# A change to a kernel

A Trainium2 kernel in raw Bass. Each change is traced through the code before it is run; then its result is given, and at the end why.

## The inputs

From the reference program:

~~~python
kernel_name = 'mk_sandwich_d1_jaxref_r4_9a8496'
~~~

The reference program's inputs, by name, type and shape:

~~~text
L0_attn_u: float32 [2, 2048, 256]
L0_attn_in_proj_w: float32 [1024, 256]
L0_attn_out_proj_w: float32 [256, 512]
L0_attn_fwd_conv_w: float32 [512, 1, 4]
L0_attn_fwd_conv_b: float32 [512]
L0_attn_fwd_x_proj_w: float32 [96, 512]
L0_attn_fwd_dt_w: float32 [512, 64]
L0_attn_fwd_dt_b: float32 [512]
L0_attn_fwd_A_log: float32 [512, 16]
L0_attn_fwd_D: float32 [512]
L0_attn_bwd_conv_w: float32 [512, 1, 4]
L0_attn_bwd_conv_b: float32 [512]
L0_attn_bwd_x_proj_w: float32 [96, 512]
L0_attn_bwd_dt_w: float32 [512, 64]
L0_attn_bwd_dt_b: float32 [512]
L0_attn_bwd_A_log: float32 [512, 16]
L0_attn_bwd_D: float32 [512]
L0_ffn_ln1_g: float32 [256]
L0_ffn_ln1_b: float32 [256]
L0_ffn_Wqkv: float32 [256, 768]
L0_ffn_Wproj: float32 [256, 256]
L0_ffn_ln2_g: float32 [256]
L0_ffn_ln2_b: float32 [256]
L0_ffn_Wgate: float32 [256, 8]
L0_ffn_W1: float32 [8, 256, 1024]
L0_ffn_b1: float32 [8, 1024]
L0_ffn_W2: float32 [8, 1024, 256]
L0_ffn_b2: float32 [8, 256]
~~~

## The kernel

This version passes the check below. Parts that the changes do not touch are left out, as marked.

~~~python
from contextlib import ExitStack
import concourse.bass as bass
from concourse import mybir
ACT = mybir.ActivationFunctionType
ALU = mybir.AluOpType
AX_X = mybir.AxisListType.X
F32 = mybir.dt.float32
BF16 = mybir.dt.bfloat16
I32 = mybir.dt.int32
U32 = mybir.dt.uint32
P = 128
B, L, D = 2, 2048, 256
NTOK = B * L
DI = 512
DT = DI // P
NS = 16
TAPS = 4
HALO = TAPS - 1
# ... lines 19 to 24 stand in the diff
KD = D // P
H, HD = 16, 16
E, CAP, FF = 8, 1024, 1024
EPS = 1e-5
# ... lines 29 to 32 left out
class Stage:
# ... lines 34 to 48 left out
    def sb(self, name, shape, dt=F32):
        return self.memory.enter_context(self.nc.sbuf_tensor(f"{self.name}_{name}", shape, dt))
    def ps(self, name, shape, dt=F32):
        return self.memory.enter_context(self.nc.psum_tensor(f"{self.name}_{name}", shape, dt))
    def sems(self, *names):
        made = [self.memory.enter_context(self.nc.semaphore(f"{self.name}_{n}")) for n in names]
        self.used += made
        return made
# ... lines 57 to 60 left out
def make_constants(nc, st):
    k = {
        "ident": st.sb("ident", [P, P]),
# ... lines 64 to 69 left out
        "passed": st.sems("passed")[0],
    }
    with Stage(nc, "const") as s:
        (filled, shaped) = s.sems("filled", "shaped")
        block = s.block()
        @block.gpsimd
        def _(pool):
            pool.memset(k["ident"][:, :], 0.0).then_inc(filled, 1)
# ... lines 78 to 92 left out
def hold(eng, k):
    eng.sem_inc(k["passed"], 1)
def ch_view(ap):
    return ap.rearrange("b (m p) l -> b p m l", p=P)
def tok_view(ap):
    return ap.rearrange("(b c j p) d -> b c p j d", b=B, c=NC, p=P)
def project_inputs(nc, k, u, in_wT, xin, sz, exp_in):
    with Stage(nc, "proj") as s:
# ... lines 101 to 112 left out
        turn = [s.ps(f"turn{i}", [P, C]) for i in range(KD)]
        mmx = [s.ps(f"mmx{i}", [P, C]) for i in range(2)]
        mmz = [s.ps(f"mmz{i}", [P, C]) for i in range(2)]
        loaded_x = s.pool_dma_sems("loaded_x0", "loaded_x1")
        stored_x = s.sems("stored_x0", "stored_x1")
        stored_z = s.sems("stored_z0", "stored_z1")
        (loaded_w, stats_done, mv_done, log_done, rstd_done, xn_done, turned, h_act, h_dve,
         x_mm, z_mm, x_out, z_out, zeroed, pads, clears) = s.sems(
# ... lines 121 to 123 left out
        xview, xinv, szv = tok_view(u), ch_view(xin), tok_view(sz)
        block = s.block()
        @block.sync
        def _(sp):
            sp.dma_start(w[:, :, :], in_wT.rearrange("(k p) m -> p k m", p=P)).then_inc(loaded_w, 16)
            sp.wait_ge(zeroed, 2)
            for b in range(B):
                sp.dma_start(xinv[b, :, :, 0:HALO], zeros[:, :, :]).then_inc(pads, 16)
                sp.dma_start(xinv[b, :, :, HALO + L:], zeros[:, :, :]).then_inc(pads, 16)
# ... lines 133 to 147 left out
        def _(pool):
            pool.memset(zeros[:, :, :], 0.0).then_inc(zeroed, 1)
            pool.memset(cleared[:, :], 0.0).then_inc(zeroed, 1)
            with pool.Fori(0, B) as b:
                for c in range(NC):
# ... lines 153 to 155 left out
                    pool.dma_start(xt[c % 2][:, :, :], xview[b, c]).then_inc(loaded_x[c % 2], 16)
            pool.wait_ge(xn_done, B * NC + 1)
            pool.dma_start(xt[0][:, :, :], xview[0, 0]).then_inc(loaded_x[0], 16)
        @block.vector
        def _(dve):
# ... lines 161 to 164 left out
            def normalize(i, n, nth):
                x = xt[i]
                dve.wait_ge(loaded_x[i], nth * 16 + 16)
# ... lines 168 to 181 left out
            def copy_turned(i, n):
# ... lines 183 to 185 left out
                dve.tensor_copy(hT[i][:, 1, :], turn[1][:, :]).then_inc(h_dve, 1)
# ... lines 187 to 199 left out
        def _(act):
# ... lines 201 to 203 left out
            def serve_ln(n):
                act.preload_act_table_set(EXP_AND_LN)
                act.wait_ge(mv_done, n + 1)
                act.activation(rstd[:, :], mv[:, :, 1], ACT.Ln, bias=k["eps"][:, :]).then_inc(log_done, 1)
                act.wait_ge(log_done, n + 1)
                act.activation(rstd[:, :], rstd[:, :], ACT.Exp, scale=-0.5).then_inc(rstd_done, 1)
            def copy_turned(i, n):
# ... lines 211 to 213 left out
                act.activation(hT[i][:, 0, :], turn[0][:, :], ACT.Copy).then_inc(h_act, 1)
# ... lines 215 to 227 left out
        def _(pe):
# ... lines 229 to 242 left out
            with pe.Fori(0, B) as b:
                for c in range(NC):
# ... lines 245 to 247 left out
                    for m in range(DT):
# ... lines 249 to 255 left out
                        pe.wait_ge(z_out, t * DT + m + 1 + 2 * DT - 2)
                        for q in range(KD):
                            last = pe.matmul(mmz[m % 2][:, :], h[:, q, m * P:(m + 1) * P], w[:, q, DI:],
                                             start=q == 0, stop=q == KD - 1)
# ... lines 260 to 269 stand in the diff
        an = s.sb("an", [P, 2, DT, NS])
        wp = s.sb("wp", [P, 2, DT, PROJ])
        wrk = s.sb("wrk", [RANK, 2, DI])
        xc = [s.sb(f"xc{i}", [P, DT, C]) for i in range(2)]
        dt = [s.sb(f"dt{i}", [P, DT, C]) for i in range(2)]
        dtx = s.sb("dtx", [P, DT, C])
        dtxT = [s.sb(f"dtxT{i}", [P, JT, DI]) for i in range(2)]
        ee = s.sb("ee", [P, DT, C])
# ... lines 278 to 284 stand in the diff
        hC = [s.sb(f"hC{i}", [P, DT, C]) for i in range(2)]
        state = s.sb("state", [P, 2, NS, DT])
        acc = s.ps("acc", [P, JT, DI])
# ... lines 288 to 293 stand in the diff
            "loaded_w", "diags", "a_raw", "a_ready", "fr_mm", "fr_out", "silu_ok", "e_ok", "u_ok", "v_ok", "d_ok",
            "ln_ok", "dt_ok", "front_ok", "stored_c", "bd_ok", "bx_mm", "da_ok", "h_ok", "hc_ok", "saved", "zeroed",
            "acc_ok", "skip_ok", "y_out", "y_stored")
# ... lines 297 to 310 stand in the diff
                back += 1
            return j - back + 1 + HELD_H
        def all_units(eng, body):
            with eng.Fori(0, B) as b:
                for c in range(NC):
                    for d in range(2):
                        body(b, c, d, (b * NC + c) * 2 + d)
        @block.sync
        def _(sp):
# ... lines 320 to 348 stand in the diff
                pool.memset(hC[i][:, :, :], 0.0).then_inc(hc_ok, HELD_HC // 2)
            pool.sem_inc(saved, HELD_SAVED)
            def front_relu_and_e(d, g):
                pool.wait_ge(e_ok, g + 1)
                pool.tensor_tensor(dt[d][:, :, :], dt[d][:, :, :], ee[:, :, :], ALU.add).then_inc(v_ok, 1)
            front_relu_and_e(0, 0)
            with pool.Fori(0, B) as b:
                pool.wait_ge(saved, b * (2 * NC * NS) + HELD_SAVED)
                hold(pool, k)
                pool.memset(state[:, :, :, :], 0.0).then_inc(zeroed, 1)
                for c in range(NC):
                    for d in range(2):
                        f = (b * NC + c) * 2 + d
                        for n in range(NS):
                            q = f * NS + n
                            h, rows = hh[n % 2], cbc[n // GROUP % 2][:, n % GROUP, :]
                            edge = C - 1 if d == 0 else 0
                            if n % GROUP == 0:
                                pool.wait_ge(loaded_c[n // GROUP % 2], f * 32 + (n // GROUP // 2) * 16 + 16)
                            for half in range(2):
                                ms = slice(2 * half, 2 * half + 2)
                                pool.wait_ge(h_ok, q * DT + 2 * half + 2 + HELD_H)
                                if half:
                                    hold(pool, k)
                                    pool.tensor_copy(state[:, d, n, :], h[:, :, edge]).then_inc(saved, 1)
                                pool.wait_ge(acc_ok, q * DT + 2 * half + 2)
# ... lines 375 to 381 stand in the diff
            def conv_out(d, f, m, group):
                if m == 0 and not (isinstance(f, int) and f < 2):
                    act.wait_ge(skip_ok, f - 1)
                    act.wait_ge(front_ok, f - 1)
                act.wait_ge(fr_mm, group + 1)
                act.activation(xc[d][:, m, :], fr[:, :], ACT.Identity, bias=cb[:, d, m:m + 1]).then_inc(fr_out, 1)
            def silu(d, f, group):
                act.wait_ge(fr_out, group + 1)
                act.activation(xc[d][:, :, :], xc[d][:, :, :], ACT.Silu).then_inc(silu_ok, 1)
                act.preload_act_table_set(EXP_AND_LN)
            def proj_out(f, group):
                if not (isinstance(f, int) and f == 0):
                    act.wait_ge(stored_c, f * 16)
                act.wait_ge(fr_mm, group + 1)
                act.activation(pr[:, :], fr[0:PROJ, :], ACT.Copy).then_inc(fr_out, 1)
            def bt_out(d, group):
                act.wait_ge(fr_mm, group + 1)
                act.activation(bt[d][:, :, :], fr[:, 0:JT * 2 * NS].rearrange("p (j n) -> p j n", j=JT), ACT.Copy
                               ).then_inc(fr_out, 1)
# ... lines 401 to 409 stand in the diff
            def front_one_plus(f):
                act.wait_ge(e_ok, f + 1)
                act.wait_ge(y_stored, f * 16 + 16)
                act.activation(uu[:, :, :], ee[:, :, :], ACT.Identity, bias=k["one"][:, :]).then_inc(u_ok, 1)
# ... lines 414 to 429 stand in the diff
                js = slice(2 * half, 2 * half + 2)
                if half == 0:
                    act.wait_ge(acc_ok, f * SUB + LAG)
                    act.wait_ge(d_ok, f + 1)
                act.activation(uu[:, js, :], acc[:, js, :], ACT.Copy).then_inc(y_out, 1)
# ... lines 435 to 439 left out
            for m in range(DT):
                conv_out(0, 0, m, m)
            silu(0, 0, 3)
            proj_out(0, 4)
            bt_out(0, 5)
            for m in range(DT):
                dt_out(0, 0, m, 6 + m)
# ... lines 447 to 454 stand in the diff
            act.wait_ge(dt_ok, 1)
            for m in range(DT):
                decay(0, 0, 0, m)
            act.wait_ge(fr_out, 14)
            spread_b(0, 0)
            def unit(b, c, d, f):
                o, g, first = 1 - d, f + 1, f * FR_ALL + FR_BEGIN
                def middle(n):
                    if n == 2:
                        for half in range(2):
                            evacuate(f, half)
                    if n == 3:
# ... lines 467 to 482 stand in the diff
                    if n == 0:
                        silu(o, g, first - 1)
                    if n == 3:
# ... lines 486 to 513 stand in the diff
                        act.wait_ge(dt_ok, g + 1)
                    for m in range(DT):
                        decay(dn, q + 1, at, m)
                    tail(n)
# ... lines 518 to 521 left out
            act.wait_ge(y_stored, 16 * (UNITS + 2))
        @block.vector
        def _(dve):
            dve.wait_ge(loaded_w, 16 * NW)
# ... lines 526 to 535 stand in the diff
            dve.tensor_scalar(an[:, :, :, :], an[:, :, :, :], -1.0, None, ALU.mult).then_inc(a_ready, 1)
            def softplus_low(d, f):
                dve.wait_ge(u_ok, f + 1)
                dve.wait_ge(v_ok, f + 1)
                dve.scalar_tensor_tensor(out=ee[:, :, :], in0=uu[:, :, :], scalar=-1.0, in1=dt[d][:, :, :],
                                         op0=ALU.add, op1=ALU.subtract).then_inc(d_ok, 1)
            def softplus(d, f):
                dve.wait_ge(ln_ok, f + 1)
                dve.wait_ge(d_ok, f + 1)
                dve.scalar_tensor_tensor(out=dt[d][:, :, :], in0=dtx[:, :, :], scalar=0.0, in1=ee[:, :, :],
                                         op0=ALU.max, op1=ALU.subtract).then_inc(dt_ok, 1)
# ... lines 547 to 555 stand in the diff
                dve.wait_ge(bx_mm, f * SUB + j + 1 + HELD_BX)
                dve.wait_ge(da_ok, f * SUB + j + 1)
                if m == 0:
                    dve.wait_ge(saved, q + 1)
                if m % 2 == 0:
                    dve.wait_ge(hc_ok, q * 2 + m // 2 + HELD_HC - 3)
                r = slice(None) if d == 0 else slice(None, None, -1)
                dve.tensor_tensor_scan(hh[n % 2][:, m, r], dA[n % 2][:, m, r], bx[bank(j)][:, r],
# ... lines 564 to 578 stand in the diff
        def _(pe):
# ... lines 580 to 597 stand in the diff
                        pe.wait_ge(silu_ok, f + 1)
                        pe.wait_ge(fr_out, group)
                    last = pe.matmul(fr[0:PROJ, :], wp[:, d, m, :], xc[d][:, m, :], start=m == 0, stop=m == DT - 1)
                    if m == DT - 1:
                        last.then_inc(fr_mm, 1)
            def turn_bc(group):
                pe.wait_ge(fr_out, group)
                hold(pe, k)
                for j in range(JT):
                    last = pe.transpose(fr[:, j * 2 * NS:(j + 1) * 2 * NS], pr[RANK:PROJ, j * P:(j + 1) * P],
                                        k["ident"][RANK:PROJ, RANK:PROJ])
                last.then_inc(fr_mm, 1)
            def dt_of(d, m, group):
                pe.wait_ge(fr_out, group)
                pe.matmul(fr[:, :], wrk[:, d, m * P:(m + 1) * P], pr[0:RANK, :], start=True, stop=True
                          ).then_inc(fr_mm, 1)
            def turn_dtx(f, j, group):
                if j == 0:
                    pe.wait_ge(front_ok, f + 1)
                pe.wait_ge(fr_out, group)
                for m in range(DT):
# ... lines 619 to 625 stand in the diff
                dt_of(0, m, 6 + m)
# ... lines 627 to 640 stand in the diff
                n, m = a // DT, a % DT
                pe.wait_ge(hc_ok, f * (2 * NS) + 2 * n + m // 2 + 1 + HELD_HC)
                if a == 0:
                    pe.wait_ge(y_out, f * 2 + 2)
                for j in range(JT):
                    last = pe.matmul(acc[:, j, m * P:(m + 1) * P], hC[n % 2][:, m, j * P:(j + 1) * P],
                                     k["ident"][:, :], start=a == 0, stop=False, is_transpose=True,
                                     skip_group_check=True)
                last.then_inc(acc_ok, 1)
            def skip(d, j):
                for m in range(DT):
                    last = pe.matmul(acc[:, j, m * P:(m + 1) * P], xc[d][:, m, j * P:(j + 1) * P],
                                     ddiag[:, d, m, :], start=False, stop=False, skip_group_check=True)
                if j == JT - 1:
                    last.then_inc(skip_ok, 1)
            FIRST = 11
            adds = {j: [j - LAG] for j in range(SUB) if not LAG <= j < 2 * FIRST - LAG}
            for j in range(FIRST, 2 * FIRST - LAG):
# ... lines 659 to 688 stand in the diff
                add(UNITS, a)
def scan_layouts(i):
    import numpy as np
    def both(name, lay):
        return np.ascontiguousarray(np.stack([lay(np.asarray(i[f"{d}_{name}"])) for d in ("fwd", "bwd")], 1))
    def vec(a):
# ... lines 695 to 702 stand in the diff
        "dtb": both("dt_b", vec),
        "alog": both("A_log", lambda a: rows(a.T)),
        "dskip": both("D", vec),
    }
def mix_and_qkv(nc, k, y, sz, u, out_wT, g1, b1, wqkv, rope, x1, xf, qk, va):
    with Stage(nc, "mix") as s:
        yf = [s.sb(f"yf{i}", [P, JT, DI]) for i in range(2)]
        yb = [s.sb(f"yb{i}", [P, JT, DI]) for i in range(2)]
        z = [s.sb(f"z{i}", [P, JT, DI]) for i in range(2)]
        ut = [s.sb(f"ut{i}", [P, JT, D]) for i in range(2)]
        tab = s.sb("tab", [P, 2, NC, JT, 2, HD // 2])
        gated = s.sb("gated", [P, JT, DI])
# ... lines 715 to 732 left out
        turn = [s.ps(f"turn{i}", [P, C]) for i in range(2)]
# ... lines 734 to 737 left out
        loaded = s.sems("loaded0", "loaded1")
        stored_v = s.pool_dma_sems("stored_v0", "stored_v1")
        stored_h = s.sems(*[f"stored_h{i}" for i in range(H // 4)])
        (loaded_w, summed, gated_ok, g_turned, g_out, o_mm, st_ok, mv_ok, log_ok, rstd_ok, n_ok, x1_ok, h_ok,
         h_turned, h_out, qk_mm, v_mm, rc_ok, rot_ok, hi_ok, rest_ok, mid_ok, lo_ok, spread, v_out, hd_turned,
         hd_out, ones_ok, x1_read) = s.sems(
# ... lines 744 to 776 left out
        def _(pool):
# ... lines 778 to 782 left out
            def gate(i, n):
                pool.wait_ge(summed, n + 1)
                pool.wait_ge(g_turned, n * DT)
                pool.tensor_tensor(gated[:, :, :], yf[i][:, :, :], z[i][:, :, :], ALU.mult).then_inc(gated_ok, 1)
# ... lines 787 to 822 left out
        def _(dve):
# ... lines 824 to 841 left out
            def add_up(i, n, nth):
                dve.wait_ge(loaded[i], nth * 64 + 64)
                dve.tensor_tensor(yf[i][:, :, :], yf[i][:, :, :], yb[i][:, :, :], ALU.add).then_inc(summed, 1)
# ... lines 845 to 847 left out
            def make_x1(i, n):
                dve.wait_ge(stored_x1, n * 16)
                normalize(x1t, po, 0, n * 3)
                dve.tensor_tensor(x1t[:, :, :], x1t[:, :, :], ut[i][:, :, :], ALU.add).then_inc(x1_ok, 1)
# ... lines 852 to 877 left out
            def chunk(b, c, t):
                i, nth = c % 2, b * HB + c // 2
                for j in range(JT):
# ... lines 881 to 895 left out
                    dve.wait_ge(hd_turned, t * H)
# ... lines 897 to 907 left out
        def _(act):
# ... lines 909 to 911 left out
            def store_heads(b, c, t, g):
                act.wait_ge(hd_out, t * H + 4 * g + 5)
# ... lines 914 to 917 left out
            def gated_copy(n, m):
                act.wait_ge(g_turned, n * DT + m + 1)
                act.wait_ge(o_mm, n)
                act.activation(gT[:, m, :], turn[m % 2][:, :], ACT.Copy).then_inc(g_out, 1)
            def rstd_of(which, n):
                act.wait_ge(mv_ok, n * 3 + which + 1)
                act.activation(rstd[:, which, :], mv[:, which, :, 1], ACT.Ln, bias=k["eps"][:, :]).then_inc(log_ok, 1)
                act.wait_ge(log_ok, n * 3 + which + 1)
                act.activation(rstd[:, which, :], rstd[:, which, :], ACT.Exp, scale=-0.5).then_inc(rstd_ok, 1)
            def h_copies(n):
                act.wait_ge(v_mm, n * JT)
                for m in range(KD):
                    act.wait_ge(h_turned, n * KD + m + 1)
                    act.activation(hT[:, m, :], turn[m % 2][:, :], ACT.Copy).then_inc(h_out, 1)
            def spread_parts(j, q):
# ... lines 933 to 939 left out
                act.activation(pt[:, 1, :, 4, :], pt[:, 1, :, 3, :], ACT.Copy).then_inc(spread, 1)
# ... lines 941 to 945 left out
            def chunk(b, c, t):
# ... lines 947 to 960 left out
                for h in range(H):
                    g = h // 4
                    act.wait_ge(hd_turned, t * H + h + 1)
                    if h % 4 == 0:
                        act.wait_ge(stored_h[g], t * 32)
                    act.activation(heads[g][:, h % 4, :, :], ph[h % 2][:, :, :], ACT.Copy).then_inc(hd_out, 1)
# ... lines 967 to 976 left out
        def _(pe):
# ... lines 978 to 1008 left out
            def chunk(b, c, t):
# ... lines 1010 to 1029 left out
                for h in range(H):
                    pe.wait_ge(hd_out, t * H + h)
# ... lines 1032 to 1051 left out
def attend(nc, k, qk, va, pick_heads, attnT):
    KT = L // P
    QUAD = C // P
# ... lines 1055 to 1063 left out
    first = [units[shares[st]:shares[st + 1]] for st in range(N2)]
# ... lines 1065 to 1070 left out
    SETS = 4
    with Stage(nc, "attend") as s:
# ... lines 1073 to 1077 left out
        diag = [s.sb(f"diag{i}", [P, QUAD, C]) for i in range(2)]
        pick = s.sb("pick", [P, 2, 64])
# ... lines 1080 to 1093 left out
        loaded = s.sems(*[f"loaded{i}" for i in range(SETS)])
        (loaded_v, loaded_pick, mx_ok, ones_ok, filled, v_ok, s1_mm, s1_read, m_ok, hi_ok, mr_ok, mid_ok, lo_ok, m_turned,
         m_rows, m_in, s2_mm, s2_read, pv_ok, pv_out, added, lden_ok, rden_ok, out_ok) = s.sems(
# ... lines 1097 to 1103 left out
        def prob_buffer(st):
            qc, quad, _ = second[st]
            if quad == qc:
                return diag[qc % 2]
            return full[(qc * (qc - 1) // 2 + quad) % 2]
        def quads_back(st):
            own = prob_buffer(st)
            back = 1
            while prob_buffer((st - 2 * back) % N2) is not own:
                back += 1
            return back
# ... lines 1115 to 1121 stand in the diff
        @block.sync
        def _(sp):
            sp.dma_start(pick[:, :, :], pick_heads).then_inc(loaded_pick, 16)
            sp.dma_start(vall[:, :, :], vav).then_inc(loaded_v, 16)
# ... lines 1126 to 1129 left out
            def head(b, hp, i, n, nth, j, turn):
                load((qk[b, hp * 2 + i, 0], qk[b, hp * 2 + i, 1]), j, n)
            heads(sp, head)
            for j in range(2):
                load((qk[0, j, 0], qk[0, j, 1]), j, B * H + j)
        @block.gpsimd
        def _(pool):
# ... lines 1137 to 1139 left out
            for i in range(2):
                pool.memset(diag[i][:, :, :], 0.0).then_inc(filled, 1)
# ... lines 1142 to 1149 left out
            pool.wait_ge(stored, 16 * B * H // 2)
        @block.vector
        def _(dve):
# ... lines 1153 to 1165 left out
            def split_max(n1):
# ... lines 1167 to 1171 left out
                dve.tensor_scalar(mparts[:, 0, :], m[:, :], -1.0, None, ALU.mult).then_inc(hi_ok, 1)
# ... lines 1173 to 1188 left out
            def normalize(nth, qc):
# ... lines 1190 to 1192 left out
                dve.tensor_tensor(out[:, qc, :], px[0:32, :], rden[:, :], ALU.mult).then_inc(out_ok, 1)
# ... lines 1194 to 1210 left out
        def _(act):
# ... lines 1212 to 1221 left out
            def evacuate(i, n, nth, qc):
                act.wait_ge(pv_ok, (n + 1) * NQ + (ends[qc] + 1) // 2)
                act.wait_ge(added, nth * NC)
                act.activation(sums[i][:, qc, :], pv[:, :], ACT.Copy).then_inc(pv_out, 1)
# ... lines 1226 to 1232 left out
            def head(b, hp, i, n, nth, j, turn):
                for st, (qc, quad, half) in enumerate(second):
# ... lines 1235 to 1237 left out
                    act.wait_ge(s2_mm, (n + SETS - 1) * N2 + st + 1)
# ... lines 1239 to 1255 left out
            act.wait_ge(m_in, (B * H + 2) * 48)
        @block.tensor
        def _(pe):
            pe.sem_inc(s2_mm, (SETS - 1) * N2)
# ... lines 1260 to 1312 left out
            def add(nth, qc):
# ... lines 1314 to 1346 left out
def head_picks():
    import numpy as np
    pick = np.zeros((4, 32, 2, 64), np.float32)
# ... lines 1350 to 1354 left out
def route(nc, k, attnT, xf, wproj, g2, b2, wgate, expert_iota, x3, exp_in, slots, gates):
    with Stage(nc, "route") as s:
        at = [s.sb(f"at{i}", [P, KD, C]) for i in range(2)]
# ... lines 1358 to 1388 left out
        turn = [s.ps(f"turn{i}", [P, C]) for i in range(KD)]
        pg = s.ps("pg", [P, JT, E])
        pc = s.ps("pc", [P, JT + 1, E])
        loaded = s.sems("loaded0", "loaded1")
        sent = s.pool_dma_sems(*[f"sent{i}" for i in range(NC)])
        (stored_x3,) = s.sems("stored_x3")
        (loaded_w, tri0, tri_ok, base_ok, o_mm, x3_ok, st_ok, mv_ok, log_ok, rstd_ok, n_ok, h_ok,
         h_turned, h_out_a, h_out_d, g_mm, max_ok, sub_ok, ex_ok, sum_ok, rec_ok, gt_ok, top_ok, topi_ok,
         chosen_ok, hot_ok, mask_ok, c_mm, rank_ok, prod_ok, place_ok, over_ok, based, slot_ok, send_ok) = s.sems(
# ... lines 1398 to 1411 left out
        def _(sp):
# ... lines 1413 to 1417 left out
            def load(b, c, t, i, nth, nth_n):
                sp.wait_ge(x3_ok, t + 1)
                sp.dma_start(at[i][:, :, :], atv[b, :, :, c * C:(c + 1) * C]).then_inc(loaded[i], 16)
# ... lines 1421 to 1443 left out
        def _(dve):
# ... lines 1445 to 1447 left out
            def make_x3(i, n):
                dve.wait_ge(o_mm, n + 1)
                dve.wait_ge(stored_x3, n * 16)
                dve.tensor_tensor(x3t[:, :, :], po[:, :, :], xt[i][:, :, :], ALU.add).then_inc(x3_ok, 1)
# ... lines 1452 to 1612 left out
def run_experts(nc, k, exp_in, w1, b1, w2, b2, exp_out):
    ST = CAP // P
    CH = CAP // C
    FT = FF // P
    with Stage(nc, "experts") as s:
# ... lines 1618 to 1625 left out
        turn = [s.ps(f"turn{i}", [P, C]) for i in range(KD * CH)]
        ph = [s.ps(f"ph{i}", [P, C]) for i in range(2)]
        py = [s.ps(f"py{i}", [P, D]) for i in range(2)]
# ... lines 1629 to 1718 left out
def combine(nc, k, exp_out, slots, gates, x3, x1, out):
    with Stage(nc, "combine") as s:
        idx = k["offsets"]
        gt = [s.sb(f"gt{i}", [P, JT, 2]) for i in range(2)]
        rows = [s.sb(f"rows{i}", [P, JT, 2, D]) for i in range(2)]
# ... lines 1724 to 1813 left out
def sandwich_block(nc, a, out):
    def scratch(name, shape, dt=F32):
        return nc.dram_tensor(f"scratch_{name}", shape, dt, kind="Internal").ap()
    xin = scratch("xin", (B, DI, L + 2 * HALO))
    sz = scratch("sz", (NTOK, DI))
    y = scratch("y", (2 * B * NC + 1, P, JT, DI))
    crows = scratch("crows", (2, NS, C))
# ... lines 1821 to 1870 left out
~~~

## The check

Each version is built for the chip and then run in the instruction-level simulator with its race detector on. The run must end, and the outputs must be finite and agree with the reference within bounds. A version can fail by a data race, a semaphore race, a deadlock, NaN or inf, wrong values, a read of memory that it has not written, or a refusal by the build. The simulator fills memory that was never written with NaN and refuses most reads of bytes that still belong to an earlier tile. The race detector takes semaphore waits and drains, with what follows from them, as order. Queue order serves between TensorE's matmuls and transposes, except in the row-tile case below; on another engine it does not order a compute instruction's write after an earlier compute instruction's read, whatever the distance. It also counts as data races, when nothing orders them, two engines on one PSUM bank and 32-partition quadrant, reads included; two matmuls from different row tiles of one tiling mode into one bank and quadrant; and two Pool instructions in which different Q7 cores both read or both write the same 16 partitions, the cores being counted from each operand's start partition. A wait on an engine's compute instruction covers its earlier compute instructions. Most reads of SBUF or PSUM bytes last written under another tensor's name are refused, padding included.

## Change 1, to the kernel above

~~~diff
--- before.py
+++ after.py
@@ -19,6 +19,8 @@
 RANK = 64
 PROJ = RANK + 2 * NS
 GROUP = 4
+STRIP = P // TAPS
+COLS = P // STRIP
 C = 512
 NC = L // C
 JT = C // P
@@ -260,10 +262,11 @@
                         last.then_inc(z_mm, 1)
 def scan_channels(nc, k, xin, crows, y, convw, convb, xpw, dtw, dtb, alog, dskip):
     with Stage(nc, "scan") as s:
-        xw = [s.sb(f"xw{i}", [P, DT, C + HALO]) for i in range(2)]
-        diag = s.sb("diag", [P, 2, DT, TAPS, P])
+        xs = [s.sb(f"xs{i}", [P, COLS, C]) for i in range(2)]
+        pick = s.sb("pick", [P, STRIP])
+        taps = s.sb("taps", [P, 2, DT, COLS, STRIP])
         ddiag = s.sb("ddiag", [P, 2, DT, P])
-        cw = s.sb("cw", [P, 2, DT, TAPS])
+        cw = s.sb("cw", [P, 2, DT, COLS])
         cb = s.sb("cb", [P, 2, DT])
         db = s.sb("db", [P, 2, DT])
         dk = s.sb("dk", [P, 2, DT])
@@ -278,7 +281,7 @@
         uu = s.sb("uu", [P, DT, C])
         pr = s.sb("pr", [PROJ, C])
         bt = [s.sb(f"bt{i}", [P, JT, 2 * NS]) for i in range(2)]
-        dBxT = [s.sb(f"dBxT{i}", [P, JT, DI]) for i in range(2)]
+        dBxT = [s.sb(f"dBxT{i}", [P, JT, DI]) for i in range(3)]
         cbc = [s.sb(f"cbc{i}", [P, GROUP, C]) for i in range(2)]
         dA = [s.sb(f"dA{i}", [P, DT, C]) for i in range(2)]
         hh = [s.sb(f"hh{i}", [P, DT, C]) for i in range(2)]
@@ -288,6 +291,7 @@
         bx = [s.ps(f"bx{i}", [P, C]) for i in range(3)]
         fr = s.ps("fr", [P, C])
         loaded_x = s.sems("loaded_x0", "loaded_x1")
+        (picked, relu_ok) = s.sems("picked", "relu_ok")
         loaded_c = s.sems("loaded_c0", "loaded_c1")
         (loaded_w, diags, a_raw, a_ready, fr_mm, fr_out, silu_ok, e_ok, u_ok, v_ok, d_ok, ln_ok, dt_ok, front_ok,
          stored_c, bd_ok, bx_mm, da_ok, h_ok, hc_ok, saved, zeroed, acc_ok, skip_ok, y_out, y_stored) = s.sems(
@@ -297,14 +301,22 @@
         NW = 7
         SUB = NS * DT
         UNITS = B * NC * 2
-        xinv = ch_view(xin)
+        xinv = xin.rearrange("b (m g r) l -> b m r g l", g=COLS, r=STRIP)
         block = s.block()
         FR_PROJ, FR_BT, FR_DT, FR_NEXT, FR_TURN, FR_LAST, FR_ALL = 0, 1, 2, 6, 9, 13, 14
         FR_BEGIN = 18
         HELD_HC, HELD_H, HELD_SAVED, HELD_BX = 16, 8, 2, 8
         LAG = 8
+        AT_DT, AT_NEXT, AT_TURN, AT_LAST, AT_SKIP = (18, 21, 24, 27), (30, 36, 41), (49, 51, 53, 55), 58, (14, 16, 19, 22)
         def bank(j):
             return 1 if j == SUB - 1 else j % 3
+        def turned_slot(n):
+            return 1 if n == NS - 1 else n % 3
+        def turned_free(n):
+            back = 1
+            while turned_slot((n - back) % NS) != turned_slot(n):
+                back += 1
+            return (n - back + 1) * DT + HELD_BX
         def bank_free(j):
             back = 1
             while bank((j - back) % SUB) != bank(j):
@@ -320,29 +332,51 @@
             for dst, src in ((cw[:, :, :, :], convw), (cb[:, :, :], convb), (db[:, :, :], dtb), (dk[:, :, :], dskip),
                              (an[:, :, :, :], alog), (wp[:, :, :, :], xpw), (wrk[:, :, :], dtw)):
                 sp.dma_start(dst, src).then_inc(loaded_w, 16)
-            def load_x(b, c, d):
+            def load_x(b, c, d, m):
                 at = c * C if d == 0 else (NC - 1 - c) * C + HALO
-                sp.dma_start(xw[d][:, :, :], xinv[b, :, :, at:at + C + HALO]).then_inc(loaded_x[d], 16)
-            for d in range(2):
-                load_x(0, 0, d)
+                for tap in range(TAPS):
+                    o = at + tap
+                    sp.dma_start(xs[m % 2][tap * STRIP:(tap + 1) * STRIP, :, :], xinv[b, m, :, :, o:o + C]
+                                 ).then_inc(loaded_x[m % 2], 16)
+            def store_c(f, d):
+                sp.wait_ge(fr_out, f * FR_ALL + 5)
+                sp.dma_start(crows[d], pr[RANK:RANK + NS, :]).then_inc(stored_c, 16)
+            def load_c(f, d, g):
+                sp.wait_ge(hc_ok, (f * NS + g * GROUP - 2 * GROUP) * 2 + 2 * GROUP + HELD_HC)
+                sp.dma_start(cbc[g % 2][:, :, :],
+                             crows[d:d + 1, g * GROUP:(g + 1) * GROUP, :].broadcast_to([P, GROUP, C])
+                             ).then_inc(loaded_c[g % 2], 16)
+            for m in range(2):
+                load_x(0, 0, 0, m)
+            for m in range(2, DT):
+                sp.wait_ge(fr_mm, m - 1)
+                load_x(0, 0, 0, m)
+            for m in range(2):
+                sp.wait_ge(fr_mm, m + 3)
+                load_x(0, 0, 1, m)
+            for m in range(2, DT):
+                sp.wait_ge(fr_mm, 14 + m - 1)
+                load_x(0, 0, 1, m)
             with sp.Fori(0, B) as b:
                 for c in range(NC):
                     for d in range(2):
                         f = (b * NC + c) * 2 + d
-                        sp.wait_ge(fr_mm, f * FR_ALL + 4)
+                        first = f * FR_ALL + FR_BEGIN
+                        nb, nc_ = (b, c + 1) if c + 1 < NC else (1 - b, 0)
+                        store_c(f, d)
+                        sp.wait_ge(stored_c, f * 16 + 16)
+                        for g in range(2):
+                            load_c(f, d, g)
+                        sp.wait_ge(fr_mm, first)
                         hold(sp, k)
-                        if c + 1 < NC:
-                            load_x(b, c + 1, d)
-                        else:
-                            load_x(1 - b, 0, d)
-                        sp.wait_ge(fr_out, f * FR_ALL + 5)
-                        sp.dma_start(crows[d], pr[RANK:RANK + NS, :]).then_inc(stored_c, 16)
-                        sp.wait_ge(stored_c, f * 16 + 16)
-                        for g in range(NS // GROUP):
-                            sp.wait_ge(hc_ok, (f * NS + g * GROUP - 2 * GROUP) * 2 + 2 * GROUP + HELD_HC)
-                            sp.dma_start(cbc[g % 2][:, :, :],
-                                         crows[d:d + 1, g * GROUP:(g + 1) * GROUP, :].broadcast_to([P, GROUP, C])
-                                         ).then_inc(loaded_c[g % 2], 16)
+                        for m in range(2):
+                            load_x(nb, nc_, d, m)
+                        for g in range(2, 4):
+                            load_c(f, d, g)
+                        for m in range(2, DT):
+                            sp.wait_ge(fr_mm, first + FR_NEXT + m - 1)
+                            hold(sp, k)
+                            load_x(nb, nc_, d, m)
         @block.gpsimd
         def _(pool):
             for i in range(2):
@@ -375,7 +409,7 @@
                                 pool.tensor_tensor(hC[n % 2][:, ms, :], h[:, ms, :],
                                                    rows.unsqueeze(1).broadcast_to([P, 2, C]), ALU.mult
                                                    ).then_inc(hc_ok, 1)
-                            if n == 7:
+                            if n == 6:
                                 front_relu_and_e(1 - d, f + 1)
         @block.scalar
         def _(act):
@@ -401,9 +435,8 @@
             def dt_out(d, f, m, group):
                 if m == 0 and not (isinstance(f, int) and f == 0):
                     act.wait_ge(dt_ok, f)
-                act.wait_ge(fr_mm, group + 1)
-                act.activation(ee[:, m, :], fr[:, :], ACT.Abs, bias=db[:, d, m:m + 1])
-                act.activation(dt[d][:, m, :], fr[:, :], ACT.Relu, bias=db[:, d, m:m + 1]).then_inc(fr_out, 1)
+                act.wait_ge(relu_ok, f * DT + m + 1)
+                act.activation(ee[:, m, :], fr[:, :], ACT.Abs, bias=db[:, d, m:m + 1]).then_inc(fr_out, 1)
             def front_exp(f, group):
                 act.wait_ge(fr_out, group + 1)
                 act.activation(ee[:, :, :], ee[:, :, :], ACT.Exp, scale=-1.0).then_inc(e_ok, 1)
@@ -414,16 +447,13 @@
             def front_log(f):
                 act.wait_ge(u_ok, f + 1)
                 act.activation(dtx[:, :, :], uu[:, :, :], ACT.Ln).then_inc(ln_ok, 1)
-            def turned_out(d, f, j, group):
-                act.wait_ge(fr_mm, group + 1)
-                act.activation(dtxT[d][:, j, :], fr[:, :], ACT.Copy).then_inc(fr_out, 1)
             def decay(d, q, n, m):
                 act.wait_ge(h_ok, q * DT + m + 1)
                 act.activation(dA[n % 2][:, m, :], dt[d][:, m, :], ACT.Exp, scale=an[:, d, m, n:n + 1]
                                ).then_inc(da_ok, 1)
             def spread_b(d, n):
                 for j in range(JT):
-                    last = act.activation(dBxT[n % 2][:, j, :], dtxT[d][:, j, :], ACT.Copy,
+                    last = act.activation(dBxT[turned_slot(n)][:, j, :], dtxT[d][:, j, :], ACT.Copy,
                                           scale=bt[d][:, j, NS + n:NS + n + 1])
                 last.then_inc(bd_ok, 1)
             def evacuate(f, half):
@@ -447,8 +477,6 @@
             front_exp(0, 9)
             front_one_plus(0)
             front_log(0)
-            for j in range(JT):
-                turned_out(0, 0, j, 10 + j)
             for m in range(DT):
                 conv_out(1, 1, m, 14 + m)
             act.wait_ge(a_ready, 1)
@@ -467,16 +495,16 @@
                         proj_out(g, first + FR_PROJ)
                     if n == 4:
                         bt_out(o, first + FR_BT)
-                    if n == 6:
-                        dt_out(o, g, 2, first + FR_DT + 2)
+                    if n in (5, 6):
+                        dt_out(o, g, n - 4, first + FR_DT + n - 4)
+                    if n == 7:
+                        front_exp(g, first + FR_DT + 3)
                     if n == 8:
-                        conv_out(d, f + 2, 0, first + FR_NEXT)
-                    if n == 10:
-                        conv_out(d, f + 2, 1, first + FR_NEXT + 1)
-                    if n == 13:
-                        turned_out(o, g, 1, first + FR_TURN + 1)
-                    if n == 14:
-                        turned_out(o, g, 3, first + FR_TURN + 3)
+                        front_one_plus(g)
+                    if n == 9:
+                        front_log(g)
+                    if n == 11:
+                        conv_out(d, f + 2, 2, first + FR_NEXT + 2)
                     if n == 15:
                         conv_out(d, f + 2, 3, first + FR_LAST)
                 def tail(n):
@@ -486,28 +514,16 @@
                         store(f)
                     if n == 4:
                         dt_out(o, g, 0, first + FR_DT)
-                    if n == 5:
-                        dt_out(o, g, 1, first + FR_DT + 1)
                     if n == 6:
                         dt_out(o, g, 3, first + FR_DT + 3)
-                    if n == 7:
-                        front_exp(g, first + FR_DT + 3)
-                    if n == 8:
-                        front_one_plus(g)
-                    if n == 9:
-                        front_log(g)
-                    if n == 11:
-                        conv_out(d, f + 2, 2, first + FR_NEXT + 2)
-                    if n == 12:
-                        turned_out(o, g, 0, first + FR_TURN)
-                    if n == 13:
-                        turned_out(o, g, 2, first + FR_TURN + 2)
+                    if n in (8, 9):
+                        conv_out(d, f + 2, n - 8, first + FR_NEXT + n - 8)
                 for n in range(NS):
                     q = f * NS + n
                     dn, at = (d, n + 1) if n + 1 < NS else (o, 0)
                     if n + 1 == NS:
                         act.wait_ge(fr_out, first + FR_TURN + JT)
-                    act.wait_ge(bx_mm, q * DT + HELD_BX)
+                    act.wait_ge(bx_mm, f * SUB + turned_free(n + 1 if n + 1 < NS else NS))
                     spread_b(dn, at)
                     middle(n)
                     if n + 1 == NS:
@@ -526,10 +542,15 @@
             dve.sem_inc(y_stored, 16)
             dve.sem_inc(h_ok, HELD_H)
             dve.tensor_scalar(an[:, :, :, :], an[:, :, :, :], 80.0, None, ALU.min).then_inc(a_raw, 1)
+            for t in range(TAPS):
+                rows = slice(t * STRIP, (t + 1) * STRIP)
+                last = dve.tensor_copy(pick[rows, :], k["ident"][rows, rows])
+            last.then_inc(picked, 1)
+            dve.wait_ge(picked, 1)
             for d in range(2):
                 for m in range(DT):
-                    for j in range(TAPS):
-                        dve.tensor_scalar(diag[:, d, m, j, :], k["ident"][:, :], cw[:, d, m, j:j + 1], None, ALU.mult)
+                    for g in range(COLS):
+                        dve.tensor_scalar(taps[:, d, m, g, :], pick[:, :], cw[:, d, m, g:g + 1], None, ALU.mult)
                     dve.tensor_scalar(ddiag[:, d, m, :], k["ident"][:, :], dk[:, d, m:m + 1], None, ALU.mult)
             dve.memset(acc[:, :, :], 0.0).then_inc(diags, 1)
             dve.wait_ge(a_raw, 2)
@@ -547,9 +568,22 @@
             def times_x(d, f):
                 dve.wait_ge(dt_ok, f + 1)
                 dve.tensor_tensor(dtx[:, :, :], dt[d][:, :, :], xc[d][:, :, :], ALU.mult).then_inc(front_ok, 1)
+            def relu(d, f, m, group):
+                if m == 0 and not (isinstance(f, int) and f == 0):
+                    dve.wait_ge(dt_ok, f)
+                dve.wait_ge(fr_mm, group + 1)
+                dve.tensor_scalar(dt[d][:, m, :], fr[:, :], db[:, d, m:m + 1], 0.0, ALU.add, ALU.max
+                                  ).then_inc(relu_ok, 1)
+            def turned_out(d, j, group):
+                dve.wait_ge(fr_mm, group + 1)
+                dve.tensor_copy(dtxT[d][:, j, :], fr[:, :]).then_inc(fr_out, 1)
+            for m in range(DT):
+                relu(0, 0, m, 6 + m)
             softplus_low(0, 0)
             softplus(0, 0)
             times_x(0, 0)
+            for j in range(JT):
+                turned_out(0, j, 10 + j)
             def scan(d, f, n, m):
                 j = n * DT + m
                 q = f * NS + n
@@ -564,15 +598,23 @@
                                        state[:, d, n, m:m + 1], ALU.mult, ALU.add).then_inc(h_ok, 1)
             def unit(b, c, d, f):
                 o, g = 1 - d, f + 1
+                first = f * FR_ALL + FR_BEGIN
                 dve.wait_ge(zeroed, b + 1)
                 for n in range(NS):
                     for m in range(DT):
                         scan(d, f, n, m)
+                        at = n * DT + m
+                        if at in AT_DT:
+                            i = AT_DT.index(at)
+                            relu(o, g, i, first + FR_DT + i)
+                        if at in AT_TURN:
+                            i = AT_TURN.index(at)
+                            turned_out(o, i, first + FR_TURN + i)
+                    if n == 8:
+                        softplus_low(o, g)
                     if n == 9:
-                        softplus_low(o, g)
+                        softplus(o, g)
                     if n == 10:
-                        softplus(o, g)
-                    if n == 11:
                         times_x(o, g)
             all_units(dve, unit)
         @block.tensor
@@ -580,18 +622,14 @@
             pe.wait_ge(loaded_w, 16 * NW)
             pe.sem_inc(bx_mm, HELD_BX)
             pe.wait_ge(diags, 1)
-            def conv(d, group, nth, m, taps):
-                for j in taps:
-                    if j == 0:
-                        if m == 0:
-                            pe.wait_ge(loaded_x[d], nth * 16 + 16)
-                        if not (isinstance(group, int) and group == 0):
-                            pe.wait_ge(fr_out, group)
-                    o = j if d == 0 else HALO - j
-                    last = pe.matmul(fr[:, :], diag[:, d, m, j, :], xw[d][:, m, o:o + C], start=j == 0,
-                                     stop=j == TAPS - 1)
-                    if j == TAPS - 1:
-                        last.then_inc(fr_mm, 1)
+            def conv(d, group, u, m):
+                pe.wait_ge(loaded_x[m % 2], (u * 2 + m // 2 + 1) * 16 * TAPS)
+                if not (isinstance(group, int) and group == 0):
+                    pe.wait_ge(fr_out, group)
+                for g in range(COLS):
+                    last = pe.matmul(fr[g * STRIP:(g + 1) * STRIP, :], taps[:, d, m, g, :], xs[m % 2][:, g, :],
+                                     start=True, stop=True, skip_group_check=True)
+                last.then_inc(fr_mm, 1)
             def proj(d, f, group, steps):
                 for m in steps:
                     if m == 0:
@@ -619,7 +657,7 @@
                     last = pe.transpose(fr[:, m * P:(m + 1) * P], dtx[:, m, j * P:(j + 1) * P], k["ident"][:, :])
                 last.then_inc(fr_mm, 1)
             for m in range(DT):
-                conv(0, m, 0, m, range(TAPS))
+                conv(0, m, 0, m)
             proj(0, 0, 4, range(DT))
             turn_bc(5)
             for m in range(DT):
@@ -627,14 +665,14 @@
             for j in range(JT):
                 turn_dtx(0, j, 10 + j)
             for m in range(DT):
-                conv(1, 14 + m, 0, m, range(TAPS))
+                conv(1, 14 + m, 1, m)
             def inject(d, f, j):
                 n, m = j // DT, j % DT
                 if m == 0:
                     pe.wait_ge(bd_ok, f * NS + n + 1)
                 pe.wait_ge(h_ok, f * SUB + bank_free(j))
                 for t in range(JT):
-                    last = pe.transpose(bx[bank(j)][:, t * P:(t + 1) * P], dBxT[n % 2][:, t, m * P:(m + 1) * P],
+                    last = pe.transpose(bx[bank(j)][:, t * P:(t + 1) * P], dBxT[turned_slot(n)][:, t, m * P:(m + 1) * P],
                                         k["ident"][:, :])
                 last.then_inc(bx_mm, 1)
             def add(f, a):
@@ -659,30 +697,27 @@
                 adds[j] = [2 * (j - FIRST), 2 * (j - FIRST) + 1]
             def unit(b, c, d, f):
                 o, g, first = 1 - d, f + 1, f * FR_ALL + FR_BEGIN
-                nth = b * NC + c + 1
                 for j in range(SUB):
                     if 7 <= j < 11:
                         proj(o, g, first + FR_PROJ, [j - 7])
                     if j == 15:
                         turn_bc(first + FR_BT)
-                    if j in (18, 22, 25, 27):
-                        m = (18, 22, 25, 27).index(j)
+                    if j in AT_DT:
+                        m = AT_DT.index(j)
                         dt_of(o, m, first + FR_DT + m)
-                    if 30 <= j < 34:
-                        conv(d, first + FR_NEXT, nth, 0, [j - 30])
-                    if 36 <= j < 40:
-                        conv(d, first + FR_NEXT + 1, nth, 1, [j - 36])
-                    if 42 <= j < 46:
-                        conv(d, first + FR_NEXT + 2, nth, 2, [j - 42])
-                    if j in (49, 51, 53, 55):
-                        turn_dtx(g, (j - 49) // 2, first + FR_TURN + (j - 49) // 2)
-                    if 57 <= j < 61:
-                        conv(d, first + FR_LAST, nth, 3, [j - 57])
+                    if j in AT_NEXT:
+                        m = AT_NEXT.index(j)
+                        conv(d, first + FR_NEXT + m, f + 2, m)
+                    if j in AT_TURN:
+                        t = AT_TURN.index(j)
+                        turn_dtx(g, t, first + FR_TURN + t)
+                    if j == AT_LAST:
+                        conv(d, first + FR_LAST, f + 2, 3)
                     inject(d, f, j)
                     for a in adds.get(j, []):
                         add(f, a)
-                    if j in (14, 16, 20, 23):
-                        skip(d, (14, 16, 20, 23).index(j))
+                    if j in AT_SKIP:
+                        skip(d, AT_SKIP.index(j))
             pe.wait_ge(hc_ok, HELD_HC)
             all_units(pe, unit)
             for a in range(-LAG, 0):
@@ -695,8 +730,10 @@
         return a.reshape(DT, P).T
     def rows(a):
         return a.T.reshape(DT, P, -1).transpose(1, 0, 2)
+    def taps(d):
+        return np.asarray(i[f"{d}_conv_w"])[:, 0, :].reshape(DT, COLS, STRIP, TAPS).transpose(3, 2, 0, 1)
     return {
-        "convw": both("conv_w", lambda a: rows(a[:, 0, :].T)),
+        "convw": np.ascontiguousarray(np.stack([taps("fwd"), taps("bwd")[::-1]], 2).reshape(P, 2, DT, COLS)),
         "convb": both("conv_b", vec),
         "xpw": both("x_proj_w", lambda a: rows(np.concatenate([a[:RANK], a[RANK + NS:], a[RANK:RANK + NS]]))),
         "dtw": both("dt_w", lambda a: a.T),
@@ -1115,7 +1152,7 @@
         block = s.block()
         def heads(eng, body):
             with eng.Fori(0, B) as b:
-                with eng.Fori(0, H // SETS) as turn:
+                for turn in range(H // SETS):
                     for j in range(SETS):
                         hp = turn * (SETS // 2) + j // 2
                         body(b, hp, j % 2, b * H + turn * SETS + j, b * (H // 2) + hp, j, b * (H // SETS) + turn)
~~~

### Trace

1. Hunks in order.
- Constants STRIP=32 and COLS=4 are new.
- Tiles `xw` and `diag` give way to `xs[2]`, `pick` and `taps`. `dBxT` gets a third buffer.
- Semaphores `picked` and `relu_ok` are new, as are `turned_slot`, `turned_free` and the AT_ tuples.
- SP gets a per-m `load_x`, and its crow loads are reordered.
- Pool's front add moves from n==7 to n==6.
- ACT: `dt_out` keeps only Abs, `turned_out` leaves, the middle/tail slots move, and the `bx_mm` wait changes.
- DVE builds `pick`/`taps`, takes `relu` and `turned_out`, and runs the softplus steps one n earlier.
- PE `conv` becomes four matmuls of 32 columns, and the last skip positions change.
- `scan_layouts` repacks `convw`. The attend head loop is unrolled in Python.

2. Conv values. `xinv` maps channel m\*128+g\*32+r to [m, r, g]. Partition tap\*32+r of `xs` therefore holds that channel shifted by tap. `pick[tap*32+r, r']` is 1 for r=r'. `taps[:, d, m, g, :]` is pick times `cw[tap*32+r, d, m, g]`. Output row g\*32+r' is the sum over taps of w·x[o+tap]. `taps(d)` transposes to (TAPS, STRIP, DT, COLS); stacking at axis 2 and reshaping gives (P,2,DT,COLS). Backward used `o = HALO - j`, so window offset t needs weight 3-t, and `taps("bwd")[::-1]` gives it. Largest index: 1536+3+3+512=2054=L+6, inside. The values agree.

3. Conv legality. Each output is `fr[g*32:(g+1)*32, :]`, starting at 0, 32, 64 or 96, with K=128 and N=512 (one bank). The Trainium skill's PSUM page says different column tiles may access one bank at once, and that `first_mm` clears per quadrant. All four use start=True on separate quadrants with the same full row span, so no row-tile conflict arises. All 128 rows and all columns of `xs` are written by the four tap DMAs.

4. `loaded_x` counts. Each m adds 64. Semaphore 0: unit 0 m0=64, m2=128; unit 1 m0=192, m2=256; unit f+2 with f=0, m0=320. PE waits (u\*2+m//2+1)\*64: u=0 gives 64/128, u=1 gives 192/256, u=2 gives 320. Could a later set fill an earlier count? A new set on a semaphore is issued only after `fr_mm` proves the conv that waited for the previous set: m=2 waits 1, m=3 waits 2, then 3, 4, 15, 16; in the loop first, first+7, first+8. Group first+6 is conv m0, so count first+7 is right. No overlap of sets or buffers.

5. Does the SP order hang? In unit f, SP waits `fr_out` f\*14+5 (proj group made in unit f-1), then `hc_ok` real f\*32-8 and f\*32, then `fr_mm` f\*14+18, the last group of unit f-1 (j=58). It then loads m0 and m1, waits real f\*32+8 and +16 (n=3, n=7), and loads m2 and m3. PE needs m2 at j=41. hc of n=7 needs scan 31 and `acc_ok` 32 within the unit, reached at j=31. Nothing there needs j≥41. In the prologue SP waits for `fr_mm` 15 and 16 before `store_c(0)`; `proj_out(0,4)` skips `stored_c`, so groups up to 17 need no crows. Closed.

6. `crows` reuse: `store_c(f)` follows SP's own `load_c` waits of unit f-1, g=1, where hc real (f-1)\*32 means every row of unit f-2 was consumed. Ordered.

7. `turned_free`. n=1: slot 1, back 2 (n=15), value 8, all of the previous unit. n=2: slot 2, back 4 (n=14), value 4, real -4, right since n=14 ends at 60. n=3: back 3, real 4. n=8: real 24. n=15: slot 1, back 2, real 56, covers n=13. The call with 16: `turned_slot(16)` is 16%3=1, while slot 0 is actually written. Back is 1, giving real 64. Slot 0 was last read at n=12 (52), so the wait is stronger than needed. Can it hang? Inject 63 needs scan 61 (`bank_free(63)`=62+8 since bank 61 is 1), `bd_ok` of n=15 and decays of n=15, both from ACT iteration 14. Conv m=3 at j=58 needs `fr_out` first+13, from DVE after scan 55. Its evacuation in `middle(15)` is needed by PE only at the next unit's j=7. No cycle.

8. `dt` chain in a middle unit. PE `dt_of(0)` at j=18 waits `fr_out` first+2, from `middle(4)`; `turn_bc` came at 15. DVE relu 0 follows scan 18, whose decays came in iteration 3. ACT `tail(4)` then does Abs. j=21: relu 1 after scan 21, decays of n=5 from iteration 4, Abs in `middle(5)`. j=24: decays of n=6 come after `middle(5)`, before `middle(6)`. j=27: same n=6 decays; Abs in `tail(6)`. `front_exp` in `middle(7)` waits first+6. Each wait points backwards.

9. `fr` bank: DVE relu waits `fr_mm`, ACT waits `relu_ok`, and PE's next group waits the ACT `fr_out`. The two readers never overlap. `turned_out` is read by DVE alone and signals `fr_out`. Does an increment from two engines make a semaphore race? Group i+1's increment waits for its `fr_mm`, which PE gives only after `fr_out` reaches i+1. The increments are totally ordered, so each wait value has one meeting increment.

10. `dt[o]` rewrite by DVE at scan 18: old ACT decays are covered by `da_ok`; the pool read by `v_ok`; DVE's own `times_x` read through `front_ok`, PE, `fr_mm`. `ee` is rewritten by ACT: `dt_ok` g covers softplus's read, earlier reads go through `u_ok` and `v_ok`. Pool's add sees relu through `relu_ok`, `fr_out`, `e_ok`. `dtxT[o]` reads by ACT end before the `bd_ok`/`bx_mm`/scan chain of the current unit; ACT rereads after `fr_out` first+13, and in the prologue after `act.wait_ge(fr_out, 14)`.

11. Pool at n==6 waits `e_ok` from `middle(7)`. That needs scan 27 and injects up to 24, neither of which needs hc of n=7. DVE `softplus_low` after n=8 needs `u_ok` (`middle(8)`) and `v_ok`. `front_one_plus` waits `y_stored` for `store(f)`, issued in an earlier tail. `softplus` after n=9 needs `front_log` in `middle(9)`. `times_x` after n=10 precedes `turn_dtx` at j=49. Closed.

12. Conv evacuations: j=30 to `tail(8)`; j=36 waits first+7, and `tail(8)` needs only scans up to 31. `tail(9)` needs scans up to 35. j=41 then meets `middle(11)`, which needs injects up to 39. Turn groups 49/51/53/55: DVE copies after the same scan, so PE's next group waits only on injects already issued. `conv_out` for f+2 waits `skip_ok` f+1 at j=22. The skips stay after adds 0 to 3 (j=11, 12).

13. Prologue. DVE waits `a_raw` 2 before relu; ACT's increment is not in the printed ACT prologue from `conv_out` onward, so it lies in left-out lines 435-439 or nearby, which come before `dt_out`. `pick` copies run within one quadrant, signalled and waited by `picked`; `diags` on the later memset covers `taps`. `tensor_scalar` with pointer add and immediate max reads one PSUM tensor and writes SBUF: legal.

14. Space: removed 16480+16384 bytes; added 16384+128+4096+8192. Net shrinks by 4064. Attend: the four turns unrolled give the same indices and wait values; its bodies are partly left out, but nothing printed depends on `turn` being a register.

15. Weighing. No fault was met. The riskiest accesses are the shared `fr` bank read by DVE then ACT, closed by `act.wait_ge(relu_ok, f * DT + m + 1)`, and the odd `turned_free(16)`, closed as a too-strong but reachable wait. The forecast is that the version passes; what remains open is left-out code and builder rules on 32-column fp32 tiles.

Verdict before the run: it passes the check (chance of passing: 83 in 100).

### Result

The version passed the check. It also gave the right result on a Trainium2 chip.

## Why change 1 passed

A near version failed with a data race:

~~~text
PsumBankConflict: PSUM bank conflict (core 0): Activation READ(scan_fr) and the earlier DVE READ(scan_fr) both use PSUM bank 7, partitions 0-31, and nothing orders them: the earlier instruction is DVE instruction #197 and engine Activation is only synchronized with DVE instructions through #195.
[cut]
~~~

From that version to this one:

~~~diff
--- before.py
+++ after.py
@@ -385,5 +385,4 @@
             def front_relu_and_e(d, g):
                 pool.wait_ge(e_ok, g + 1)
-                pool.wait_ge(relu_ok, (g + 1) * DT)
                 pool.tensor_tensor(dt[d][:, :, :], dt[d][:, :, :], ee[:, :, :], ALU.add).then_inc(v_ok, 1)
             front_relu_and_e(0, 0)
@@ -437,5 +436,5 @@
                 if m == 0 and not (isinstance(f, int) and f == 0):
                     act.wait_ge(dt_ok, f)
-                act.wait_ge(fr_mm, group + 1)
+                act.wait_ge(relu_ok, f * DT + m + 1)
                 act.activation(ee[:, m, :], fr[:, :], ACT.Abs, bias=db[:, d, m:m + 1]).then_inc(fr_out, 1)
             def front_exp(f, group):
@@ -628,6 +627,4 @@
                 if not (isinstance(group, int) and group == 0):
                     pe.wait_ge(fr_out, group)
-                if m == 0 and not (isinstance(u, int) and u == 0):
-                    pe.wait_ge(relu_ok, (u - 1) * DT + DT if not isinstance(u, int) else DT)
                 for g in range(COLS):
                     last = pe.matmul(fr[g * STRIP:(g + 1) * STRIP, :], taps[:, d, m, g, :], xs[m % 2][:, g, :],
@@ -649,8 +646,6 @@
                                         k["ident"][RANK:PROJ, RANK:PROJ])
                 last.then_inc(fr_mm, 1)
-            def dt_of(d, f, m, group):
+            def dt_of(d, m, group):
                 pe.wait_ge(fr_out, group)
-                if m:
-                    pe.wait_ge(relu_ok, f * DT + m)
                 pe.matmul(fr[:, :], wrk[:, d, m * P:(m + 1) * P], pr[0:RANK, :], start=True, stop=True
                           ).then_inc(fr_mm, 1)
@@ -667,5 +662,5 @@
             turn_bc(5)
             for m in range(DT):
-                dt_of(0, 0, m, 6 + m)
+                dt_of(0, m, 6 + m)
             for j in range(JT):
                 turn_dtx(0, j, 10 + j)
@@ -710,5 +705,5 @@
                     if j in AT_DT:
                         m = AT_DT.index(j)
-                        dt_of(o, g, m, first + FR_DT + m)
+                        dt_of(o, m, first + FR_DT + m)
                     if j in AT_NEXT:
                         m = AT_NEXT.index(j)
~~~

The place most easily broken is PSUM tile `fr`: the change moves Relu from ACT to DVE and leaves Abs on ACT, so two engines read one bank for each dt group. `act.wait_ge(relu_ok, f * DT + m + 1)` keeps the reads apart. It also carries `fr_mm`, since `relu` waits `fr_mm` first, and Abs's `fr_out` then tells PE that both reads are done.

The near version had `act.wait_ge(fr_mm, group + 1)` there. DVE and ACT both started from the same matmul. The message names an ACT read and an earlier DVE read of `scan_fr`, bank 7, partitions 0-31, with ACT synchronized only through DVE #195 and the reader being #197. The pair is likely Abs against `relu`. Its extra `relu_ok` waits on Pool and PE ordered the write of `dt` before Pool's add, and PE's next write of `fr` after the relu, but not the two reads. Now `relu_ok`, `fr_out`, `e_ok` give Pool and PE the same order by chain.

The deciding rule is in the check's text and the message: reads count too. The Trainium skill's PSUM page says a ScalarE read with a VectorE read in one bank and quadrant raises `PSUM_COLLISION`, so the near version would likely be harmed on a chip (not run).

The trace in hindsight. The forecast was right. One count is short: step 11 says that Pool's wait at n==6 needs injects up to 24, but scan 27 waits for `bx_mm` of inject 27. PE reaches that inject with adds only up to a=18 (n=4), so it still needs no hc of n=7 and the step's conclusion holds. Step 9 decided it: it found the two readers of `fr` and the order `relu_ok`, then `fr_out`, and step 15 quoted the wait that closes it. Recounted and sound: the `turned_free` values 8, 4 and real 64 in step 7, the loads at `fr_mm` first+7 in step 4, the space change of -4064 bytes in step 14. Step 13 rested on the left-out ACT increment of `a_raw`, and step 14 on attend bodies partly left out. The pass and the chip run settle these for the inputs used, and the doubt about 32-column fp32 tiles too.

To carry over. When one of two reads of the same matmul group in a PSUM tile moves to another engine, check that the second reader waits on the first reader's semaphore, or on something that follows from it, and not only on the matmul's; waits added on the next write or on a later consumer do not order the two reads.
